# A change to a kernel

A Trainium2 kernel in raw Bass. Each change is traced through the code before it is run; then its result is given, and at the end why.

## The inputs

From the reference program:

~~~python
kernel_name = 'mk_prb_d2_jaxref_r8_f5b2c4'
~~~

The reference program's inputs, by name, type and shape:

~~~text
L0_attn_x: float32 [16, 256, 128]
L0_attn_Wq: float32 [128, 128]
L0_attn_Wk: float32 [128, 128]
L0_attn_Wv: float32 [128, 128]
L0_attn_Wo: float32 [128, 128]
L0_ffn_Wg: float32 [128, 8]
L0_ffn_bg: float32 [8]
L0_ffn_W1: float32 [8, 128, 512]
L0_ffn_b1: float32 [8, 512]
L0_ffn_W2: float32 [8, 512, 128]
L0_ffn_b2: float32 [8, 128]
L1_attn_w_qkv: float32 [128, 384]
L1_attn_w_proj: float32 [128, 128]
L1_attn_b_proj: float32 [128]
L1_ffn_W_r: float32 [128, 128]
L1_ffn_W_k: float32 [128, 128]
L1_ffn_W_v: float32 [128, 128]
L1_ffn_mu_r: float32 [128]
L1_ffn_mu_k: float32 [128]
~~~

## The kernel

This version passes the check below. Parts that the changes do not touch are left out, as marked.

~~~python
from contextlib import ExitStack
import numpy as np
import concourse.bass as bass
from concourse import mybir
P = 128
D = 128
H, DH = 16, 8
B, T = 16, 256
TOK = B * T
NT = TOK // P
GT = 4
NG = NT // GT
NE, HID, TOPK = 8, 512, 2
NC = HID // P
NS = TOK * TOPK // P + NE - 1
EPS_LN, EPS_DEN, EPS_GATE = 1e-5, 1e-6, 1e-8
BIG = 3.0e38
BIAS2, BIASP, NBIAS = NE * HID, NE * HID + NE * D, NE * HID + NE * D + D
CONSTS = {}
_at = 0
for _name, _n in (("ident", P), ("tri_incl", P), ("tri_excl", P), ("ones", P), ("head_block", P),
                  ("iota", P), ("cos", 2 * 2 * P), ("sin", 2 * 2 * P), ("first", NE), ("tile_no", NT),
# ... lines 23 to 25 left out
NCONST = _at
def constant_table():
    c = np.zeros((P, NCONST), np.float32)
    row, col = np.arange(P)[:, None], np.arange(P)[None, :]
    def put(name, a):
        lo, hi = CONSTS[name]
        c[:, lo:hi] = a
# ... lines 33 to 42 left out
    cos = np.tile(np.concatenate([cos, cos], 1), (1, 2 * H))
    sin = np.tile(np.concatenate([sin, -sin], 1), (1, 2 * H))
    put("cos", cos.reshape(2, P, 2 * D).transpose(1, 0, 2).reshape(P, -1))
    put("sin", sin.reshape(2, P, 2 * D).transpose(1, 0, 2).reshape(P, -1))
    put("first", NE - np.arange(NE))
    put("tile_no", 1 + np.arange(NT))
    put("pair_no", 2 * row + np.arange(TOPK))
    put("slot_row", TOK * TOPK + 256 + row + P * np.arange(NS))
    return c
def build(nc, x_in, Wq, Wk, Wv, Wo, Wg, bg, W1, b1, W2, b2, w_qkv, w_proj, b_proj, W_r, W_k, W_v,
          mu_r, mu_k, consts, out):
    f32, bf16, i32 = mybir.dt.float32, mybir.dt.bfloat16, mybir.dt.int32
    ALU, ACT, AX = mybir.AluOpType, mybir.ActivationFunctionType, mybir.AxisListType
    ds = bass.ds
    st = ExitStack()
    def sbuf(name, shape, dt=f32):
        return st.enter_context(nc.sbuf_tensor(name, shape, dt))
    def sem(name):
        return st.enter_context(nc.semaphore(name))
    xn_dram = nc.dram_tensor("xn_rows", (TOK, D), f32, kind="Internal").ap()
    y_dram = nc.dram_tensor("expert_rows", (TOK * TOPK + NS * P, D), f32, kind="Internal").ap()
    cst = sbuf("cst", [P, NCONST])
    def const(name):
        lo, hi = CONSTS[name]
        return cst[:, lo:hi]
    ident = const("ident")
    x_sb = sbuf("x_sb", [P, NT, D])
    xn = [sbuf(f"xn{p}", [P, GT, D]) for p in range(2)]
# ... lines 71 to 111 left out
    pos_lo = sbuf("pos_lo", [P, TOPK, NT])
    pos_hi = sbuf("pos_hi", [P, TOPK, NT])
    hot_lo = [sbuf(f"hot_lo{p}", [P, TOPK * GT, P], bf16) for p in range(2)]
    hot_hi = [sbuf(f"hot_hi{p}", [P, TOPK, GT, NS], bf16) for p in range(2)]
    hot_val = [sbuf(f"hot_val{p}", [P, 2, TOPK, GT, NS], bf16) for p in range(2)]
    cmp8 = sbuf("cmp8", [P, NS, NE])
    tab = sbuf("tab", [P, 4, NS])
    tabi = sbuf("tabi", [P, NS], i32)
    slot_exp = sbuf("slot_exp", [P, NS], i32)
    slot_tok = sbuf("slot_tok", [P, NS], i32)
    slot_dst = sbuf("slot_dst", [P, NS], i32)
    NX = 4
    xg = [sbuf(f"xg{n}", [P, D]) for n in range(NX)]
    ye = [sbuf(f"ye{n}", [P, D]) for n in range(NX)]
    xgT = [sbuf(f"xgT{n}", [P, P]) for n in range(2)]
    hid = [sbuf(f"hid{n}", [P, HID]) for n in range(2)]
    hidT = [sbuf(f"hidT{n}", [P, NC, P]) for n in range(2)]
    outer = [rope_a[p][:, :, :].rearrange("p a b -> p (a b)") for p in range(2)]
    cq = rope_b[0][:, :, :].rearrange("p a b -> p (a b)")
    cqk = rope_b[1][:, 0, 0:D]
    num = rope_b[1][:, 0, D:2 * D]
    y_tok = rope_b[1][:, 1, 0:D]
    yT0 = rope_b[1][:, 1, D:2 * D]
    den = rope_b[1][:, 2, 0:H]
    rden = rope_b[1][:, 2, H:2 * H]
    ps = [st.enter_context(nc.psum_tensor(f"bank{n}", [P, 512], f32)) for n in range(8)]
    for n in range(8):
        ps[n] = ps[n][:, :]
# ... lines 140 to 152 left out
    ropeb_ready, ropea_ready, rot_ready, phi_parts, phi_ready = (
        sem("ropeb_ready"), sem("ropea_ready"), sem("rot_ready"), sem("phi_parts"), sem("phi_ready"))
    xg_in = [sem(f"xg_in{n}") for n in range(NX)]
    xgT_ps, xgT_ready, up_ps, gelu_ready = sem("xgT_ps"), sem("xgT_ready"), sem("up_ps"), sem("gelu_ready")
    hT_ps, hT_ready, down_ps, ye_ready = sem("hT_ps"), sem("hT_ready"), sem("down_ps"), sem("ye_ready")
    ye_out = [sem(f"ye_out{n}") for n in range(NX)]
    outer_ready, cum_ps, cq_ready, num_ready, y_ready = (
        sem("outer_ready"), sem("cum_ps"), sem("cq_ready"), sem("num_ready"), sem("y_ready"))
    den_ready, rden_ready, yT_ps, yT_ready, o_ps, x_attn = (
        sem("den_ready"), sem("rden_ready"), sem("yT_ps"), sem("yT_ready"), sem("o_ps"), sem("x_attn"))
    ITS = NG // 2
    def after_first(it):
        return not (isinstance(it, int) and it == 0)
    def wait_alone(v, s, value):
        v.wait_ge(s, value)
        nc.vector.memset(scrap[:, :], 0.0)
    def norm1_vector(v, it):
# ... lines 170 to 178 left out
        for p in range(2):
            g = it * 2 + p
            v.wait_ge(rstd_ready, g + 1)
            if after_first(it):
                v.wait_ge(xT_ps, g - 1)
                v.wait_ge(xn_saved[p], it * 16)
# ... lines 185 to 187 left out
            last.then_inc(xn_ready, 1)
    def rstd_pool(pool, g, p):
        pool.wait_ge(ln_mv, g + 1)
        nc.gpsimd.tensor_tensor(ve[p][:, :], mv[p][:, :, 1], eps_ln[:, :], ALU.add).then_inc(ve_ready, 1)
        pool.wait_ge(ve_ready, g + 1)
        nc.gpsimd.tensor_tensor(rstd[p][:, :], ve[p][:, :], mhalf[:, :],
                                ALU.pow).then_inc(rstd_ready, 1)
    def norm1_tensor(pe, it):
        for p in range(2):
            g = it * 2 + p
            pe.wait_ge(xn_ready, g + 1)
            if after_first(it):
                pe.wait_ge(xT_ready, g - 1)
            for k in range(GT):
                last = nc.tensor.transpose(ps[p][:, k * P:(k + 1) * P], xn[p][:, k, :], ident)
            last.then_inc(xT_ps, 1)
            pe.wait_ge(xT_ready, g + 1)
            if after_first(it):
                pe.wait_ge(lg_ready, g - 1)
            for k in range(GT):
                last = nc.tensor.matmul(ps[2 + p][:, k * NE:(k + 1) * NE], xT[p][:, k, :], wg_sb[:, :],
                                        start=True, stop=True)
            last.then_inc(lg_ps, 1)
            for k in range(GT):
                if after_first(it) or p:
                    pe.wait_ge(qkv_raw, g * GT + k - (GT - 1))
                nc.tensor.matmul(ps[4 + k][:, 0:3 * D], xT[p][:, k, :],
                                 wT[:, 0:3, :].rearrange("p a b -> p (a b)"), start=True, stop=True
                                 ).then_inc(qkv_ps, 1)
    def norm1_scalar(act, it):
        for p in range(2):
            g = it * 2 + p
            act.wait_ge(xT_ps, g + 1)
            if after_first(it):
                act.wait_ge(qkv_ps, (g - 1) * GT)
            nc.scalar.copy(xT[p][:, :, :].rearrange("p a b -> p (a b)"), ps[p]).then_inc(xT_ready, 1)
            act.wait_ge(lg_ps, g + 1)
            nc.scalar.copy(lg[:, ds(g * GT, GT), :].rearrange("p a e -> p (a e)"),
                           ps[2 + p][:, 0:GT * NE]).then_inc(lg_ready, 1)
            for k in range(GT):
                act.wait_ge(qkv_ps, g * GT + k + 1)
                nc.scalar.copy(qkv3[:, ds(g * GT + k, 1), :].rearrange("p a c -> p (a c)"),
                               ps[4 + k][:, 0:3 * D]).then_inc(qkv_raw, 1)
    def gather(pool, j):
        n = j % NX
        if j >= NX:
            pool.wait_ge(xgT_ps, j - NX + 1)
        pool.indirect_dma_start(out=xg[n][:, :], out_offset=None, in_=xn_dram,
                                in_offset=bass.IndirectOffsetOnAxis(ap=slot_tok[:, j:j + 1], axis=0)
                                ).then_inc(xg_in[n], 16)
    def scatter(pool, j):
        n = j % NX
        pool.wait_ge(ye_ready, j + 1)
        pool.indirect_dma_start(out=y_dram, out_offset=bass.IndirectOffsetOnAxis(ap=slot_dst[:, j:j + 1], axis=0),
                                in_=ye[n][:, :], in_offset=None).then_inc(ye_out[n], 16)
    def slot(base, s):
        return base + s
    def xg_transpose(pe, base, s):
        j, n = slot(base, s), s % NX
        q = s // NX
        pe.wait_ge(xg_in[n], (base // NX + q + 1) * 16)
        if not (isinstance(j, int) and j < 1):
            pe.wait_ge(xgT_ready, j)
        nc.tensor.transpose(ps[6][:, 0:P], xg[n][:, :], ident).then_inc(xgT_ps, 1)
    def up(pe, base, s, e):
        j, p = slot(base, s), s % 2
        pe.wait_ge(xgT_ready, j + 1)
        if not (isinstance(j, int) and j < 2):
            pe.wait_ge(gelu_ready, j - 1)
        nc.tensor.matmul(ps[3 + p], xgT[p][:, :], w1_sb[:, ds(e, 1), :], start=True, stop=False)
        nc.tensor.matmul(ps[3 + p], ones_bf[0:3, :], bias3[:, ds(e * HID, HID)],
                         start=False, stop=True).then_inc(up_ps, 1)
    def down(pe, base, s, e):
        j, p = slot(base, s), s % 2
        pe.wait_ge(gelu_ready, j + 1)
        if not (isinstance(j, int) and j < 1):
            pe.wait_ge(hT_ready, j)
        for c in range(NC):
            last = nc.tensor.transpose(ps[5][:, c * P:(c + 1) * P], hid[p][:, c * P:(c + 1) * P], ident)
        last.then_inc(hT_ps, 1)
        pe.wait_ge(hT_ready, j + 1)
        if not (isinstance(j, int) and j < 1):
            pe.wait_ge(ye_ready, j)
        y = ps[7][:, 0:D]
        nc.tensor.matmul(y, ones_bf[0:3, :], bias3[:, ds(e * D + BIAS2, D)], start=True, stop=False)
        for c in range(NC):
            last = nc.tensor.matmul(y, hidT[p][:, c, :], w2_sb[:, ds(e * NC + c, 1), :],
                                    start=False, stop=(c == NC - 1))
        last.then_inc(down_ps, 1)
    def expert_scalar(act, base, s):
        j, p, n = slot(base, s), s % 2, s % NX
        xgT_copy(act, base, s + 2)
        gelu(act, base, s + 1)
        act.wait_ge(down_ps, j + 1)
        if not (isinstance(j, int) and j < NX):
            act.wait_ge(ye_out[n], (base // NX) * 16)
        nc.scalar.copy(ye[n][:, :], ps[7][:, 0:D]).then_inc(ye_ready, 1)
    def xgT_copy(act, base, s):
        j, p = slot(base, s), s % 2
        act.wait_ge(xgT_ps, j + 1)
        if not (isinstance(j, int) and j < 2):
            act.wait_ge(up_ps, j - 1)
        nc.scalar.copy(xgT[p][:, :], ps[6][:, 0:P]).then_inc(xgT_ready, 1)
    def gelu(act, base, s):
        j, p = slot(base, s), s % 2
        act.wait_ge(up_ps, j + 1)
        if not (isinstance(j, int) and j < 2):
            act.wait_ge(hT_ps, j - 1)
        nc.scalar.activation(hid[p][:, :], ps[3 + p], ACT.Gelu_apprx_tanh).then_inc(gelu_ready, 1)
    def hidT_copy(v, base, s):
        j, p = slot(base, s), s % 2
        v.wait_ge(hT_ps, j + 1)
        if not (isinstance(j, int) and j < 2):
            v.wait_ge(down_ps, j - 1)
        nc.vector.tensor_copy(hidT[p][:, :, :].rearrange("p a b -> p (a b)"), ps[5]).then_inc(hT_ready, 1)
    def attn_outer(v, b, r):
        i = b * 2 + r
        k = qkv3[:, ds(i, 1), D:2 * D].rearrange("p a (h d) -> p (a h) d", d=DH)
        vv = qkv3[:, ds(i, 1), 2 * D:3 * D].rearrange("p a (h e) -> p (a h) e", e=DH)
        if not (isinstance(b, int) and b == 0):
            v.wait_ge(cum_ps, b * 2)
        nc.vector.tensor_tensor(outer[r].rearrange("p (h d e) -> p h d e", d=DH, e=DH),
                                k.unsqueeze(3).broadcast_to([P, H, DH, DH]),
                                vv.unsqueeze(2).broadcast_to([P, H, DH, DH]), ALU.mult).then_inc(outer_ready, 1)
    def attn_cumsum(pe, b, r):
        i = b * 2 + r
        pe.wait_ge(outer_ready, i + 1)
        if not (isinstance(i, int) and i == 0):
            pe.wait_ge(cq_ready, i * 2)
            pe.wait_ge(x_attn, i)
        for half in range(2):
            cols = slice(half * 512, half * 512 + 512)
            nc.tensor.matmul(ps[half], const("tri_incl"), outer[r][:, cols], start=True, stop=(r == 0))
            if r:
                nc.tensor.matmul(ps[half], const("ones"), outer[0][:, cols], start=False, stop=True)
        last = nc.tensor.matmul(ps[2][:, 0:D], const("tri_incl"), qkv3[:, ds(i, 1), D:2 * D],
                                start=True, stop=(r == 0))
        if r:
            last = nc.tensor.matmul(ps[2][:, 0:D], const("ones"), qkv3[:, ds(i - 1, 1), D:2 * D],
                                    start=False, stop=True)
        last.then_inc(cum_ps, 1)
    def attn_apply(v, b, r):
        i = b * 2 + r
        q = qkv3[:, ds(i, 1), 0:D].rearrange("p a c -> p (a c)")
        v.wait_ge(cum_ps, i + 1)
        nc.vector.tensor_tensor(cqk, ps[2][:, 0:D], q, ALU.mult).then_inc(cq_ready, 1)
        for half in range(2):
            last = nc.vector.tensor_tensor(
                cq[:, half * 512:half * 512 + 512].rearrange("p (c e) -> p c e", e=DH),
                ps[half].rearrange("p (c e) -> p c e", e=DH),
                qkv3[:, ds(i, 1), half * 64:half * 64 + 64].rearrange("p a c -> p (a c)").unsqueeze(2).broadcast_to([P, 64, DH]),
                ALU.mult)
        last.then_inc(cq_ready, 1)
        v.wait_ge(cq_ready, i * 2 + 1)
        nc.vector.tensor_reduce(den, cqk.rearrange("p (h d) -> p h d", d=DH), AX.X, ALU.add).then_inc(den_ready, 1)
        v.wait_ge(den_ready, i * 2 + 1)
        nc.vector.tensor_scalar(den, den, EPS_DEN, None, ALU.max).then_inc(den_ready, 1)
        v.wait_ge(den_ready, i * 2 + 2)
        nc.vector.reciprocal(rden, den).then_inc(rden_ready, 1)
        v.wait_ge(cq_ready, i * 2 + 2)
        nc.vector.tensor_reduce(num.rearrange("p (h e) -> p h e", e=DH),
                                cq.rearrange("p (h d e) -> p h e d", d=DH, e=DH), AX.X, ALU.add).then_inc(num_ready, 1)
        v.wait_ge(num_ready, i + 1)
        v.wait_ge(rden_ready, i + 1)
        if not (isinstance(i, int) and i == 0):
            v.wait_ge(yT_ps, i)
        nc.vector.tensor_tensor(y_tok.rearrange("p (h e) -> p h e", e=DH), num.rearrange("p (h e) -> p h e", e=DH),
                                rden.unsqueeze(2).broadcast_to([P, H, DH]), ALU.mult).then_inc(y_ready, 1)
    def attn_project(pe, i):
        pe.wait_ge(y_ready, i + 1)
        nc.tensor.transpose(ps[2][:, P:2 * P], y_tok, ident).then_inc(yT_ps, 1)
        pe.wait_ge(yT_ready, i + 1)
        nc.tensor.matmul(ps[2][:, 2 * P:3 * P], yT0, wT[:, 3, :], start=True, stop=True).then_inc(o_ps, 1)
    def attn_yT(act, i):
        act.wait_ge(yT_ps, i + 1)
        if not (isinstance(i, int) and i == 0):
            act.wait_ge(o_ps, i)
        nc.scalar.copy(yT0, ps[2][:, P:2 * P]).then_inc(yT_ready, 1)
    def attn_add(v, i):
        v.wait_ge(o_ps, i + 1)
        xi = x_sb[:, ds(i, 1), :].rearrange("p a c -> p (a c)")
        nc.vector.tensor_tensor(xi, ps[2][:, 2 * P:3 * P], xi, ALU.add).then_inc(x_attn, 1)
    at = [0]
    def view(n):
        at[0] += n
        return qkv[:, at[0] - n:at[0]]
    GP = GT * P
# ... lines 375 to 402 left out
    def late(g):
        return not isinstance(g, int)
    def load_y(sp, it, p):
        g = it * 2 + p
        if late(it):
            sp.wait_ge(x1_ready, g - 1)
        sp.dma_start(ymoe[p].rearrange("p (n c) -> p n c", n=GT),
                     y_dram[0:TOK * TOPK, :].rearrange("(n p k) d -> p n (k d)", p=P, k=TOPK)[:, ds(g * GT, GT), :]
                     ).then_inc(y_in[p], 16)
    def front_vector(v, it, p):
        g = it * 2 + p
        v.wait_ge(y_in[p], (it + 1) * 16)
        for k in range(TOPK):
            for n in range(GT):
                xi = x_sb[:, ds(g * GT + n, 1), :].rearrange("p a c -> p (a c)")
                last = nc.vector.scalar_tensor_tensor(
                    out=xi, in0=ymoe[p][:, (n * TOPK + k) * D:(n * TOPK + k + 1) * D],
                    scalar=sel[k][:, ds(g * GT + n, 1)], in1=xi, op0=ALU.mult, op1=ALU.add)
            last.then_inc(x1_part if k == 0 else x1_ready, 1)
            wait_alone(v, x1_part if k == 0 else x1_ready, g + 1)
        for n in range(GT):
            last = nc.vector.bn_stats(stats[p][:, n, :], x_sb[:, ds(g * GT + n, 1), :])
# ... lines 425 to 429 left out
    def norm2_vector(v, it, p):
        g = it * 2 + p
        v.wait_ge(rstd2_ready, g + 1)
        if late(it):
            v.wait_ge(xT2_ps, g - 1)
        for n in range(GT):
            last = nc.vector.tensor_scalar(xn[p][:, n, :], x_sb[:, ds(g * GT + n, 1), :].rearrange("p a c -> p (a c)"),
                                           mv[p][:, n, 0:1], rstd[p][:, n:n + 1], ALU.subtract, ALU.mult)
        last.then_inc(xn2_ready, 1)
    def xT2_of(p):
        return xT2[p].rearrange("p (b t) -> p b t", t=T + 1)
    def mix_vector(v, it, p):
        g = it * 2 + p
        v.wait_ge(mu_x, g + 1)
        for m in range(2):
            t = mix_t[p][m].rearrange("p (b t) -> p b t", t=T)
            last = nc.vector.scalar_tensor_tensor(out=t, in0=xT2_of(p)[:, :, 0:T], scalar=one_mu[:, m:m + 1],
                                                  in1=t, op0=ALU.mult, op1=ALU.add)
        last.then_inc(mixed, 1)
    def back_vector(v, it, p):
# ... lines 450 to 456 left out
        v.wait_ge(kf_ps, g + 1)
        nc.vector.tensor_scalar(k_act, ps[5], 0.0, None, ALU.max).then_inc(kact_ready, 1)
        v.wait_ge(kact_ready, g * 2 + 1)
        nc.vector.tensor_tensor(k_act, k_act, k_act, ALU.mult).then_inc(kact_ready, 1)
        v.wait_ge(er_ready, g + 1)
        nc.vector.tensor_scalar(sig, e_r, 1.0, None, ALU.add).then_inc(sig_parts, 1)
        v.wait_ge(KV_ps, g + 1)
        for b in range(2):
# ... lines 465 to 485 left out
    def front_scalar(act, it, p):
        g = it * 2 + p
        act.wait_ge(xT2_ps, g + 1)
        if late(it):
            act.wait_ge(kv_ps, g - 1)
            act.wait_ge(mixed, g - 1)
        nc.scalar.copy(xT2_of(p)[:, :, 1:T + 1], ps[7].rearrange("p (b t) -> p b t", t=T)).then_inc(xT2_ready, 1)
        act.wait_ge(xT2_ready, g + 1)
        if late(it):
            act.wait_ge(kf_ps, g - 1)
        for m in range(2):
            last = nc.scalar.activation(mix_t[p][m].rearrange("p (b t) -> p b t", t=T), xT2_of(p)[:, :, 1:T + 1],
                                        ACT.Copy, scale=mu[:, m:m + 1])
        last.then_inc(mu_x, 1)
# ... lines 500 to 523 left out
        nc.scalar.activation(e_r, ps[4], ACT.Exp, scale=-1.0).then_inc(er_ready, 1)
    def front_tensor(pe, it, p):
        g = it * 2 + p
        pe.wait_ge(xn2_ready, g + 1)
        if late(it) or p:
            pe.wait_ge(xT2_ready, g)
        for n in range(GT):
            last = nc.tensor.transpose(ps[7][:, n * P:(n + 1) * P], xn[p][:, n, :], ident)
        last.then_inc(xT2_ps, 1)
    def back_tensor(pe, it, p):
# ... lines 534 to 543 left out
        if notfirst:
            pe.wait_ge(yT1_ready, g)
        nc.tensor.matmul(ps[1], wqkv2[:, 0:D], xT2_of(p)[:, :, 1:T + 1], start=True, stop=True).then_inc(q_ps, 1)
        pe.wait_ge(mixed, g + 1)
        if notfirst:
# ... lines 549 to 553 left out
        if notfirst:
            pe.wait_ge(kact_ready, g * 2 - 1)
        nc.tensor.matmul(ps[5], wT[:, 5, :], mix_t[p][1], start=True, stop=True).then_inc(kf_ps, 1)
        pe.wait_ge(phik_ready, g + 1)
        pe.wait_ge(v_ready, g + 1)
# ... lines 559 to 579 left out
        for n in range(GT):
            o = ps[3][:, n * P:(n + 1) * P]
            nc.tensor.matmul(o, yT1[:, n * P:(n + 1) * P], wproj[:, :], start=True, stop=False)
            last = nc.tensor.matmul(o, ones_bf[0:3, :], bias3[:, BIASP:BIASP + D], start=False, stop=True)
        last.then_inc(pr_ps, 1)
    def rstd2(pool, it, p):
        g = it * 2 + p
        pool.wait_ge(ln2_mv, g + 1)
        nc.gpsimd.tensor_tensor(ve[p][:, :], mv[p][:, :, 1], eps_ln[:, :], ALU.add).then_inc(ve2_ready, 1)
        pool.wait_ge(ve2_ready, g + 1)
        nc.gpsimd.tensor_tensor(rstd[p][:, :], ve[p][:, :], mhalf[:, :], ALU.pow).then_inc(rstd2_ready, 1)
    NFULL = NT // 2
    SPI = 4
    TAIL = NS - NFULL * SPI
    with nc.Block() as block:
        @block.sync
        def _(sp):
# ... lines 597 to 602 left out
            def save(it):
                for p in range(2):
                    g = it * 2 + p
                    sp.wait_ge(xn_ready, g + 1)
                    sp.dma_start(xn_dram.rearrange("(n p) d -> p n d", p=P)[:, ds(g * GT, GT), :], xn[p][:, :, :]
                                 ).then_inc(xn_saved[p], 16)
            save(0)
            with sp.Fori(1, ITS) as it:
                save(it)
            for n in range(NX):
                sp.wait_ge(ye_out[n], 16 * len(range(n, NS, NX)))
            load_y(sp, 0, 0)
            load_y(sp, 0, 1)
            def save_out(it, p):
                g = it * 2 + p
                sp.wait_ge(res_ready, g + 1)
                sp.dma_start(out.rearrange("b t d -> (b t) d").rearrange("(n p) d -> p n d", p=P)[:, ds(g * GT, GT), :],
                             res[p].rearrange("p (n d) -> p n d", n=GT)).then_inc(out_done[p], 16)
            with sp.Fori(1, ITS) as it:
                for p in range(2):
                    load_y(sp, it, p)
# ... lines 624 to 628 left out
        def _(act):
# ... lines 630 to 641 left out
            act.wait_ge(wT_ps, 1)
            nc.scalar.copy(wT[:, 0:4, :].rearrange("p a b -> p (a b)"), ps[4]).then_inc(wT_ready, 1)
            nc.scalar.copy(wT[:, 4:7, :].rearrange("p a b -> p (a b)"), ps[5][:, 0:3 * P]).then_inc(wT_ready, 1)
            act.wait_ge(bias_split, 5)
            for n in range(3):
# ... lines 647 to 649 left out
            norm1_scalar(act, 0)
            with act.Fori(1, ITS) as it:
                norm1_scalar(act, it)
            act.wait_ge(gate_in, 1)
            nc.scalar.activation(rt[3][:, :, :], rt[3][:, :, :], ACT.Exp).then_inc(gate_exp, 1)
            def phi(it):
                for p in range(2):
                    g = it * 2 + p
                    act.wait_ge(rot_ready, g + 1)
                    nc.scalar.activation(rope_b[p][:, :, :], rope_a[p][:, :, :], ACT.Exp)
                    nc.scalar.activation(rope_a[p][:, :, :], rope_a[p][:, :, :], ACT.Relu).then_inc(phi_parts, 1)
            with act.Fori(0, ITS) as it:
                phi(it)
            xgT_copy(act, 0, 0)
            gelu(act, 0, 0)
            xgT_copy(act, 0, 1)
            def body(b, base):
                for s in range(SPI):
                    expert_scalar(act, base, s)
                    if s % 2:
                        attn_yT(act, b * 2 + s // 2)
            body(0, 0)
            with act.Fori(1, NFULL) as b:
                body(b, b * SPI)
            for j in range(NFULL * SPI, NS):
                if j + 2 < NS:
                    xgT_copy(act, 0, j + 2)
                if j + 1 < NS:
                    gelu(act, 0, j + 1)
                n = j % NX
                act.wait_ge(down_ps, j + 1)
                act.wait_ge(ye_out[n], (j // NX) * 16)
                nc.scalar.copy(ye[n][:, :], ps[7][:, 0:D]).then_inc(ye_ready, 1)
            act.wait_ge(pads, 3)
            front_scalar(act, 0, 0)
            front_scalar(act, 0, 1)
            back_scalar(act, 0, 0)
            back_scalar(act, 0, 1)
            with act.Fori(1, ITS) as it:
                for p in range(2):
                    front_scalar(act, it, p)
                    back_scalar(act, it, p)
        @block.gpsimd
        def _(pool):
            nc.gpsimd.memset(mhalf[:, :], -0.5).then_inc(pool_const, 1)
            nc.gpsimd.memset(eps_ln[:, :], EPS_LN).then_inc(pool_const, 1)
            pool.wait_ge(pool_const, 2)
            def rs(it):
                for p in range(2):
                    rstd_pool(pool, it * 2 + p, p)
            rs(0)
            with pool.Fori(1, ITS) as it:
                rs(it)
            pool.wait_ge(consts_in, 16)
            def sine(it):
                for p in range(2):
                    g = it * 2 + p
                    pool.wait_ge(qkv_raw, g * GT + GT)
                    if after_first(it):
                        pool.wait_ge(phi_ready, g - 1)
                    for n in range(2):
                        last = nc.gpsimd.tensor_tensor(
                            rope_b[p][:, 2 * n:2 * n + 2, :], qkv3[:, ds(g * GT + 2 * n, 2), 0:2 * D],
                            const("sin").rearrange("p (t c) -> p t c", t=2), ALU.mult)
                    last.then_inc(ropeb_ready, 1)
            sine(0)
            with pool.Fori(1, ITS) as it:
                sine(it)
            pool.wait_ge(idx_ready, 2)
            for p in range(2):
                pool.wait_ge(xn_saved[p], 16 * ITS)
            for j in range(2):
                gather(pool, j)
            for j in range(NS):
                if j + 2 < NS:
                    gather(pool, j + 2)
                scatter(pool, j)
            for p in range(2):
                rstd2(pool, 0, p)
            with pool.Fori(1, ITS) as it:
                for p in range(2):
                    rstd2(pool, it, p)
        @block.tensor
        def _(pe):
            pe.wait_ge(consts_in, 16)
            pe.wait_ge(wts_in, 16 * 8)
            for n in range(7):
                last = nc.tensor.transpose(ps[4 + n // 4][:, (n % 4) * P:(n % 4 + 1) * P], w_raw[:, n, :], ident)
            last.then_inc(wT_ps, 1)
            pe.wait_ge(wT_ready, 2)
            norm1_tensor(pe, 0)
            with pe.Fori(1, ITS) as it:
                norm1_tensor(pe, it)
            pe.wait_ge(rank_in, 1)
            flat = "p a e -> p (a e)"
            pe.wait_ge(lg_ready, NG)
            nc.tensor.matmul(ps[0][:, 0:NT * NE], tri_bf[:, :], m_bf[:, :, :].rearrange(flat), start=True, stop=False)
            nc.tensor.matmul(ps[0][:, 0:NT * NE], ones_bf[:, :], cex_bf[:, :, :].rearrange(flat), start=False, stop=True)
            nc.tensor.matmul(ps[1][:, 0:NE], ones_bf[:, :], cin_bf[:, :], start=True, stop=True).then_inc(rank_ps, 1)
            def table(it, first):
                for p in range(2):
                    g = it * 2 + p
                    pe.wait_ge(hot_ready, g + 1)
                    for n in range(TOPK * GT):
                        k, i = n // GT, n % GT
                        last = nc.tensor.matmul(ps[2][:, 0:2 * NS], hot_lo[p][:, n, :], hot_val[p][:, :, k, i, :],
                                                start=(first and p == 0 and n == 0), stop=False, skip_group_check=True)
                    last.then_inc(tab_ps, 1)
            table(0, True)
            with pe.Fori(1, ITS) as it:
                table(it, False)
            pe.wait_ge(exp_ready, 1)
            pe.wait_ge(late_in, 16 * 4)
            pe.wait_ge(bias_rows, 16 * 9)
            pe.wait_ge(idx_ready, 2)
            e_up, e_dn = pe.alloc_register("expert_up"), pe.alloc_register("expert_down")
            def expert(reg, j):
                pe.reg_load(reg, slot_exp[0:1, ds(j, 1)])
                return pe.snap(reg, min_val=0, max_val=NE - 1)
            xg_transpose(pe, 0, 0)
            xg_transpose(pe, 0, 1)
            up(pe, 0, 0, expert(e_up, 0))
            def body(b, base, first):
                for s in range(SPI):
                    xg_transpose(pe, base, s + 2)
                    up(pe, base, s + 1, expert(e_up, base + (s + 1)))
                    if s % 2 == 0:
                        attn_cumsum(pe, b, s // 2)
                    down(pe, base, s, expert(e_dn, base + s))
                    if s % 2:
                        attn_project(pe, b * 2 + s // 2)
            body(0, 0, True)
            with pe.Fori(1, NFULL) as b:
                body(b, b * SPI, False)
            for j in range(NFULL * SPI, NS):
                if j + 2 < NS:
                    xg_transpose(pe, 0, j + 2)
                if j + 1 < NS:
                    up(pe, 0, j + 1, expert(e_up, j + 1))
                down(pe, 0, j, expert(e_dn, j))
            pe.wait_ge(pads, 3)
            front_tensor(pe, 0, 0)
            front_tensor(pe, 0, 1)
            back_tensor(pe, 0, 0)
            back_tensor(pe, 0, 1)
            with pe.Fori(1, ITS) as it:
                for p in range(2):
                    front_tensor(pe, it, p)
                    back_tensor(pe, it, p)
        @block.vector
        def _(v):
            TT, TS, RED = nc.vector.tensor_tensor, nc.vector.tensor_scalar, nc.vector.tensor_reduce
# ... lines 802 to 818 left out
            v.wait_ge(x_rest, 16)
            with v.Fori(1, ITS) as it:
                norm1_vector(v, it)
            n_route = [0]
            def done(ins):
                n_route[0] += 1
                ins.then_inc(route, 1)
                v.wait_ge(route, n_route[0])
            def per_tile(a):
                return a.unsqueeze(2).broadcast_to([P, NT, NE])
            def per_expert(a):
                return a.unsqueeze(1).broadcast_to([P, NT, NE])
            def row(n):
                return r32[:, n, :]
# ... lines 833 to 837 left out
            for k in range(TOPK):
                done(RED(row(k), cur, AX.X, ALU.max))
                done(TT(A3[0], cur, per_tile(row(k)), ALU.is_equal))
                done(TT(A3[0], A3[0], per_expert(const("first")), ALU.mult))
                done(RED(row(2), A3[0], AX.X, ALU.max))
                done(TT(oh[k][:, :, :], per_expert(const("first")), per_tile(row(2)), ALU.is_equal))
                if k == 0:
                    TT(A3[3], logits, per_tile(row(0)), ALU.subtract).then_inc(gate_in, 1)
# ... lines 846 to 857 left out
            v.wait_ge(rank_ps, 1)
            done(TS(e8[:, 0, :], ps[1][:, 0:NE], float(P - 1), None, ALU.add))
            done(nc.vector.tensor_copy(e8i[:, 0, :], e8[:, 0, :]))
            done(TS(e8i[:, 1, :], e8i[:, 0, :], 7, None, ALU.logical_shift_right))
            done(nc.vector.tensor_copy(e8[:, 1, :], e8i[:, 1, :]))
            a_, b2_ = 1, 2
# ... lines 864 to 880 left out
            def onehots(it):
                for p in range(2):
                    g = it * 2 + p
                    if after_first(it):
                        v.wait_ge(tab_ps, g - 1)
                    for n in range(TOPK * GT):
                        k, i = n // GT, n % GT
                        TS(hot_lo[p][:, n, :], iota_bf[:, :], pos_lo[:, k, ds(g * GT + i, 1)], None, ALU.is_equal)
                    for k in range(TOPK):
                        last = TT(hot_hi[p][:, k, :, :], iota_bf[:, 0:NS].unsqueeze(1).broadcast_to([P, GT, NS]),
# ... lines 891 to 893 left out
                    for k in range(TOPK):
                        TT(hot_val[p][:, 0, k, :, :], hot_hi[p][:, k, :, :],
                           const("tile_no")[:, ds(g * GT, GT)].unsqueeze(2).broadcast_to([P, GT, NS]), ALU.mult)
                        last = TS(hot_val[p][:, 1, k, :, :], hot_hi[p][:, k, :, :], const("pair_no")[:, k:k + 1], None, ALU.mult)
                    last.then_inc(hot_ready, 1)
            onehots(0)
            with v.Fori(1, ITS) as it:
                onehots(it)
            done(TT(cmp8[:, :, :], const("iota")[:, 0:NS].unsqueeze(2).broadcast_to([P, NS, NE]),
                    ends.unsqueeze(1).broadcast_to([P, NS, NE]), ALU.is_ge))
            done(RED(tab[:, 0, :], cmp8[:, :, :], AX.X, ALU.add))
            done(TS(tab[:, 0, :], tab[:, 0, :], float(NE - 1), None, ALU.min))
            nc.vector.tensor_copy(slot_exp[:, :], tab[:, 0, :]).then_inc(exp_ready, 1)
            v.wait_ge(tab_ps, NG)
            done(TS(tab[:, 1, :], ps[2][:, 0:NS], float(2 * P), -float(2 * P), ALU.mult, ALU.add))
            TS(tab[:, 3, :], ps[2][:, 0:NS], 0.0, None, ALU.is_equal)
            done(TT(tab[:, 2, :], ps[2][:, NS:2 * NS], tab[:, 1, :], ALU.add))
            done(TT(tab[:, 3, :], tab[:, 3, :], const("slot_row"), ALU.mult))
            done(TT(tab[:, 3, :], tab[:, 3, :], tab[:, 2, :], ALU.add))
            nc.vector.tensor_copy(slot_dst[:, :], tab[:, 3, :]).then_inc(idx_ready, 1)
            done(TS(tab[:, 2, :], tab[:, 2, :], 0.0, None, ALU.max))
            done(nc.vector.tensor_copy(tabi[:, :], tab[:, 2, :]))
            TS(slot_tok[:, :], tabi[:, :], 1, None, ALU.logical_shift_right).then_inc(idx_ready, 1)
            v.wait_ge(gate_exp, 1)
            RED(row(5), A3[3], AX.X, ALU.add)
# ... lines 919 to 929 left out
            def rotary(it):
                for p in range(2):
                    g = it * 2 + p
                    if after_first(it):
                        v.wait_ge(phi_ready, g - 1)
                    for n in range(2):
                        last = TT(rope_a[p][:, 2 * n:2 * n + 2, :], qkv3[:, ds(g * GT + 2 * n, 2), 0:2 * D],
                                  const("cos").rearrange("p (t c) -> p t c", t=2), ALU.mult)
                    last.then_inc(ropea_ready, 1)
                    v.wait_ge(ropea_ready, g + 1)
                    v.wait_ge(ropeb_ready, g + 1)
                    a4 = rope_a[p][:, :, :].rearrange("p n (c f w) -> p (n c) f w", f=2, w=DH // 2)
                    b4 = rope_b[p][:, :, :].rearrange("p n (c f w) -> p (n c) f w", f=2, w=DH // 2)
                    for f in range(2):
                        last = TT(a4[:, :, f, :], a4[:, :, f, :], b4[:, :, 1 - f, :], ALU.add)
                    last.then_inc(rot_ready, 1)
                for p in range(2):
                    g = it * 2 + p
                    v.wait_ge(phi_parts, g + 1)
                    for n in range(2):
                        last = nc.vector.scalar_tensor_tensor(
                            out=qkv3[:, ds(g * GT + 2 * n, 2), 0:2 * D], in0=rope_b[p][:, 2 * n:2 * n + 2, :], scalar=1.0,
                            in1=rope_a[p][:, 2 * n:2 * n + 2, :], op0=ALU.min, op1=ALU.add)
                    last.then_inc(phi_ready, 1)
            v.wait_ge(qkv_raw, NT)
            rotary(0)
            with v.Fori(1, ITS) as it:
                rotary(it)
            v.wait_ge(phi_ready, NG)
            def body(b, base):
                attn_outer(v, b, 0)
                for s in range(SPI):
                    if s % 2 == 1:
                        attn_apply(v, b, s // 2)
                        if s == 1:
                            attn_outer(v, b, 1)
                    hidT_copy(v, base, s)
                    if s % 2 == 1:
                        attn_add(v, b * 2 + s // 2)
            body(0, 0)
            with v.Fori(1, NFULL) as b:
                body(b, b * SPI)
            for j in range(NFULL * SPI, NS):
                hidT_copy(v, 0, j)
            v.wait_ge(x_attn, NT)
            v.wait_ge(o_ps, NT)
            for p in range(2):
                nc.vector.memset(xT2_of(p)[:, :, 0:1], 0.0).then_inc(pads, 1)
            nc.vector.memset(v_aug.rearrange("p (n c) -> p n c", c=D + 1)[:, :, D:D + 1], 1.0).then_inc(pads, 1)
            for p in range(2):
                front_vector(v, 0, p)
            for p in range(2):
                norm2_vector(v, 0, p)
            for p in range(2):
                mix_vector(v, 0, p)
            for p in range(2):
                back_vector(v, 0, p)
            with v.Fori(1, ITS) as it:
                for p in range(2):
                    front_vector(v, it, p)
# ... lines 990 to 993 left out
_INS = ['L0_attn_x', 'L0_attn_Wq', 'L0_attn_Wk', 'L0_attn_Wv', 'L0_attn_Wo', 'L0_ffn_Wg', 'L0_ffn_bg', 'L0_ffn_W1',
        'L0_ffn_b1', 'L0_ffn_W2', 'L0_ffn_b2', 'L1_attn_w_qkv', 'L1_attn_w_proj', 'L1_attn_b_proj', 'L1_ffn_W_r',
        'L1_ffn_W_k', 'L1_ffn_W_v', 'L1_ffn_mu_r', 'L1_ffn_mu_k']
def kernel(**inputs):
    import concourse.bacc as _bacc
    from concourse.bass_utils import run_bass_kernel_spmd as _run
    nc = _bacc.Bacc("TRN2", target_bir_lowering=False, num_devices=1)
    arrays, args = {}, []
    for name in _INS:
        a = np.ascontiguousarray(inputs[name])
        arrays[f"in_{name}"] = a
        args.append(nc.dram_tensor(f"in_{name}", a.shape, mybir.dt.from_np(a.dtype), kind="ExternalInput").ap())
    arrays["in_consts"] = constant_table()
    args.append(nc.dram_tensor("in_consts", (P, NCONST), mybir.dt.float32, kind="ExternalInput").ap())
    out = nc.dram_tensor("out_0", (B, T, D), mybir.dt.float32, kind="ExternalOutput").ap()
# ... lines 1009 to 1012 left out
~~~

## The check

Each version is built for the chip and then run in the instruction-level simulator with its race detector on. The run must end, and the outputs must be finite and agree with the reference within bounds. A version can fail by a data race, a semaphore race, a deadlock, NaN or inf, wrong values, a read of memory that it has not written, or a refusal by the build. The simulator fills memory that was never written with NaN and refuses most reads of bytes that still belong to an earlier tile.

## Change 1, to the kernel above

~~~diff
--- before.py
+++ after.py
@@ -121,6 +121,7 @@
     slot_tok = sbuf("slot_tok", [P, NS], i32)
     slot_dst = sbuf("slot_dst", [P, NS], i32)
     NX = 4
+    AHEAD = 6
     xg = [sbuf(f"xg{n}", [P, D]) for n in range(NX)]
     ye = [sbuf(f"ye{n}", [P, D]) for n in range(NX)]
     xgT = [sbuf(f"xgT{n}", [P, P]) for n in range(2)]
@@ -257,7 +258,7 @@
         nc.tensor.matmul(ps[3 + p], xgT[p][:, :], w1_sb[:, ds(e, 1), :], start=True, stop=False)
         nc.tensor.matmul(ps[3 + p], ones_bf[0:3, :], bias3[:, ds(e * HID, HID)],
                          start=False, stop=True).then_inc(up_ps, 1)
-    def down(pe, base, s, e):
+    def hid_transpose(pe, base, s):
         j, p = slot(base, s), s % 2
         pe.wait_ge(gelu_ready, j + 1)
         if not (isinstance(j, int) and j < 1):
@@ -265,6 +266,8 @@
         for c in range(NC):
             last = nc.tensor.transpose(ps[5][:, c * P:(c + 1) * P], hid[p][:, c * P:(c + 1) * P], ident)
         last.then_inc(hT_ps, 1)
+    def down(pe, base, s, e):
+        j, p = slot(base, s), s % 2
         pe.wait_ge(hT_ready, j + 1)
         if not (isinstance(j, int) and j < 1):
             pe.wait_ge(ye_ready, j)
@@ -274,13 +277,11 @@
             last = nc.tensor.matmul(y, hidT[p][:, c, :], w2_sb[:, ds(e * NC + c, 1), :],
                                     start=False, stop=(c == NC - 1))
         last.then_inc(down_ps, 1)
-    def expert_scalar(act, base, s):
-        j, p, n = slot(base, s), s % 2, s % NX
-        xgT_copy(act, base, s + 2)
-        gelu(act, base, s + 1)
+    def out_copy(act, base, s):
+        j, n = slot(base, s), s % NX
         act.wait_ge(down_ps, j + 1)
         if not (isinstance(j, int) and j < NX):
-            act.wait_ge(ye_out[n], (base // NX) * 16)
+            act.wait_ge(ye_out[n], (base // NX + s // NX) * 16)
         nc.scalar.copy(ye[n][:, :], ps[7][:, 0:D]).then_inc(ye_ready, 1)
     def xgT_copy(act, base, s):
         j, p = slot(base, s), s % 2
@@ -294,12 +295,21 @@
         if not (isinstance(j, int) and j < 2):
             act.wait_ge(hT_ps, j - 1)
         nc.scalar.activation(hid[p][:, :], ps[3 + p], ACT.Gelu_apprx_tanh).then_inc(gelu_ready, 1)
-    def hidT_copy(v, base, s):
+    def hidT_copy(act, base, s):
         j, p = slot(base, s), s % 2
-        v.wait_ge(hT_ps, j + 1)
+        act.wait_ge(hT_ps, j + 1)
         if not (isinstance(j, int) and j < 2):
-            v.wait_ge(down_ps, j - 1)
-        nc.vector.tensor_copy(hidT[p][:, :, :].rearrange("p a b -> p (a b)"), ps[5]).then_inc(hT_ready, 1)
+            act.wait_ge(down_ps, j - 1)
+        nc.scalar.copy(hidT[p][:, :, :].rearrange("p a b -> p (a b)"), ps[5]).then_inc(hT_ready, 1)
+    def expert_scalar(act, base, s, last=NS):
+        if 0 <= s + 3 < last:
+            xgT_copy(act, base, s + 3)
+        if 0 <= s + 2 < last:
+            gelu(act, base, s + 2)
+        if 0 <= s + 1 < last:
+            hidT_copy(act, base, s + 1)
+        if s >= 0:
+            out_copy(act, base, s)
     def attn_outer(v, b, r):
         i = b * 2 + r
         k = qkv3[:, ds(i, 1), D:2 * D].rearrange("p a (h d) -> p (a h) d", d=DH)
@@ -314,7 +324,8 @@
         pe.wait_ge(outer_ready, i + 1)
         if not (isinstance(i, int) and i == 0):
             pe.wait_ge(cq_ready, i * 2)
-            pe.wait_ge(x_attn, i)
+        if not (isinstance(i, int) and i < 2):
+            pe.wait_ge(x_attn, i - 1)
         for half in range(2):
             cols = slice(half * 512, half * 512 + 512)
             nc.tensor.matmul(ps[half], const("tri_incl"), outer[r][:, cols], start=True, stop=(r == 0))
@@ -338,6 +349,7 @@
                 qkv3[:, ds(i, 1), half * 64:half * 64 + 64].rearrange("p a c -> p (a c)").unsqueeze(2).broadcast_to([P, 64, DH]),
                 ALU.mult)
         last.then_inc(cq_ready, 1)
+    def attn_divide(v, i):
         v.wait_ge(cq_ready, i * 2 + 1)
         nc.vector.tensor_reduce(den, cqk.rearrange("p (h d) -> p h d", d=DH), AX.X, ALU.add).then_inc(den_ready, 1)
         v.wait_ge(den_ready, i * 2 + 1)
@@ -353,9 +365,12 @@
             v.wait_ge(yT_ps, i)
         nc.vector.tensor_tensor(y_tok.rearrange("p (h e) -> p h e", e=DH), num.rearrange("p (h e) -> p h e", e=DH),
                                 rden.unsqueeze(2).broadcast_to([P, H, DH]), ALU.mult).then_inc(y_ready, 1)
+    def attn_transpose(pe, i):
+        pe.wait_ge(y_ready, i + 1)
+        if not (isinstance(i, int) and i == NT - 1):
+            pe.wait_ge(cq_ready, i * 2 + 3)
+        nc.tensor.transpose(ps[2][:, P:2 * P], y_tok, ident).then_inc(yT_ps, 1)
     def attn_project(pe, i):
-        pe.wait_ge(y_ready, i + 1)
-        nc.tensor.transpose(ps[2][:, P:2 * P], y_tok, ident).then_inc(yT_ps, 1)
         pe.wait_ge(yT_ready, i + 1)
         nc.tensor.matmul(ps[2][:, 2 * P:3 * P], yT0, wT[:, 3, :], start=True, stop=True).then_inc(o_ps, 1)
     def attn_yT(act, i):
@@ -660,26 +675,19 @@
                     nc.scalar.activation(rope_a[p][:, :, :], rope_a[p][:, :, :], ACT.Relu).then_inc(phi_parts, 1)
             with act.Fori(0, ITS) as it:
                 phi(it)
-            xgT_copy(act, 0, 0)
-            gelu(act, 0, 0)
-            xgT_copy(act, 0, 1)
+            for s in range(-3, 0):
+                expert_scalar(act, 0, s)
             def body(b, base):
                 for s in range(SPI):
                     expert_scalar(act, base, s)
-                    if s % 2:
-                        attn_yT(act, b * 2 + s // 2)
+                    if s % 2 and after_first(b * 2 + s // 2):
+                        attn_yT(act, b * 2 + s // 2 - 1)
             body(0, 0)
             with act.Fori(1, NFULL) as b:
                 body(b, b * SPI)
+            attn_yT(act, NT - 1)
             for j in range(NFULL * SPI, NS):
-                if j + 2 < NS:
-                    xgT_copy(act, 0, j + 2)
-                if j + 1 < NS:
-                    gelu(act, 0, j + 1)
-                n = j % NX
-                act.wait_ge(down_ps, j + 1)
-                act.wait_ge(ye_out[n], (j // NX) * 16)
-                nc.scalar.copy(ye[n][:, :], ps[7][:, 0:D]).then_inc(ye_ready, 1)
+                expert_scalar(act, 0, j)
             act.wait_ge(pads, 3)
             front_scalar(act, 0, 0)
             front_scalar(act, 0, 1)
@@ -718,11 +726,11 @@
             pool.wait_ge(idx_ready, 2)
             for p in range(2):
                 pool.wait_ge(xn_saved[p], 16 * ITS)
-            for j in range(2):
+            for j in range(AHEAD):
                 gather(pool, j)
             for j in range(NS):
-                if j + 2 < NS:
-                    gather(pool, j + 2)
+                if j + AHEAD < NS:
+                    gather(pool, j + AHEAD)
                 scatter(pool, j)
             for p in range(2):
                 rstd2(pool, 0, p)
@@ -766,27 +774,37 @@
             def expert(reg, j):
                 pe.reg_load(reg, slot_exp[0:1, ds(j, 1)])
                 return pe.snap(reg, min_val=0, max_val=NE - 1)
-            xg_transpose(pe, 0, 0)
-            xg_transpose(pe, 0, 1)
-            up(pe, 0, 0, expert(e_up, 0))
-            def body(b, base, first):
+            def expert_tensor(base, s, last=NS, between=None):
+                if 0 <= s + 3 < last:
+                    xg_transpose(pe, base, s + 3)
+                if 0 <= s + 2 < last:
+                    up(pe, base, s + 2, expert(e_up, base + (s + 2)))
+                if 0 <= s + 1 < last:
+                    hid_transpose(pe, base, s + 1)
+                if between:
+                    between()
+                if s >= 0:
+                    down(pe, base, s, expert(e_dn, base + s))
+            def body(b, base):
                 for s in range(SPI):
-                    xg_transpose(pe, base, s + 2)
-                    up(pe, base, s + 1, expert(e_up, base + (s + 1)))
+                    i = b * 2 + s // 2
                     if s % 2 == 0:
-                        attn_cumsum(pe, b, s // 2)
-                    down(pe, base, s, expert(e_dn, base + s))
-                    if s % 2:
-                        attn_project(pe, b * 2 + s // 2)
-            body(0, 0, True)
+                        expert_tensor(base, s, between=lambda: attn_cumsum(pe, b, s // 2))
+                    elif after_first(i):
+                        attn_transpose(pe, i - 1)
+                        expert_tensor(base, s)
+                        attn_project(pe, i - 1)
+                    else:
+                        expert_tensor(base, s)
+            for s in range(-3, 0):
+                expert_tensor(0, s)
+            body(0, 0)
             with pe.Fori(1, NFULL) as b:
-                body(b, b * SPI, False)
+                body(b, b * SPI)
+            attn_transpose(pe, NT - 1)
+            attn_project(pe, NT - 1)
             for j in range(NFULL * SPI, NS):
-                if j + 2 < NS:
-                    xg_transpose(pe, 0, j + 2)
-                if j + 1 < NS:
-                    up(pe, 0, j + 1, expert(e_up, j + 1))
-                down(pe, 0, j, expert(e_dn, j))
+                expert_tensor(0, j)
             pe.wait_ge(pads, 3)
             front_tensor(pe, 0, 0)
             front_tensor(pe, 0, 1)
@@ -956,21 +974,23 @@
             with v.Fori(1, ITS) as it:
                 rotary(it)
             v.wait_ge(phi_ready, NG)
-            def body(b, base):
-                attn_outer(v, b, 0)
-                for s in range(SPI):
-                    if s % 2 == 1:
-                        attn_apply(v, b, s // 2)
-                        if s == 1:
-                            attn_outer(v, b, 1)
-                    hidT_copy(v, base, s)
-                    if s % 2 == 1:
-                        attn_add(v, b * 2 + s // 2)
-            body(0, 0)
-            with v.Fori(1, NFULL) as b:
-                body(b, b * SPI)
-            for j in range(NFULL * SPI, NS):
-                hidT_copy(v, 0, j)
+            def tile(b, r, last=False):
+                i = b * 2 + r
+                attn_apply(v, b, r)
+                if not last:
+                    attn_outer(v, b + r, 1 - r)
+                attn_divide(v, i)
+                if after_first(i):
+                    attn_add(v, i - 1)
+            attn_outer(v, 0, 0)
+            for r in range(2):
+                tile(0, r)
+            with v.Fori(1, NFULL - 1) as b:
+                for r in range(2):
+                    tile(b, r)
+            tile(NFULL - 1, 0)
+            tile(NFULL - 1, 1, last=True)
+            attn_add(v, NT - 1)
             v.wait_ge(x_attn, NT)
             v.wait_ge(o_ps, NT)
             for p in range(2):
~~~

### Trace

1. Hunks in order.
- `AHEAD = 6` is new, beside `NX = 4`.
- `down` splits into `hid_transpose` (hid, bank 5, hT_ps) and `down` (hidT, bank 7, down_ps).
- `expert_scalar` splits out `out_copy` (bank 7, ye, ye_out, ye_ready).
- `hidT_copy` moves to ACT (bank 5, hidT, hT_ready). A new `expert_scalar` runs depths s+3, s+2, s+1, s.
- `attn_cumsum` now waits for x_attn >= i-1 instead of i (banks 0, 1, 2).
- `attn_apply` ends early; the rest becomes `attn_divide` (den, num, y_tok).
- `attn_transpose` leaves `attn_project` (bank 2 columns 128:256, yT_ps) and adds a cq_ready wait except for the last tile.
- ACT, Pool and PE loops: deeper prologue, gathers six ahead, projection one tile late.
- Vector loop: `tile`, with `attn_add` one tile late.

2. Gather depth: six gathers over four xg slots. Does gather 4 overwrite slot 0 early? `pool.wait_ge(xgT_ps, j - NX + 1)` gives xgT_ps >= 1 for j=4 and >= 2 for j=5. PE transposes 0 and 1 come in prologue steps s=-3 and -2 and need only gathers 0 and 1. In Pool's loop, gather j+6 waits for xgT_ps >= j+3, supplied by PE step j-1. That step needs ye from earlier slots only, so scatter j, issued after it, is not needed. The last gather is 70 (NS = 64+7 = 71). On xg_in[n], gather j+4 is issued only after transpose j, which itself waited for the earlier count of 16, so the counts do not mix. This closes.

3. Expert pipeline, middle step s, slots relative to base.
- PE: transpose s+3 needs xgT_ready >= s+3. `up` s+2 needs xgT_ready >= s+3 and gelu_ready >= s+1. `hid_transpose` s+1 needs gelu_ready >= s+2 and hT_ready >= s+1. `down` s needs hT_ready >= s+1 and ye_ready >= s.
- ACT: copy s+3 needs xgT_ps >= s+4 and up_ps >= s+2. Gelu s+2 needs up_ps >= s+3 and hT_ps >= s+1. hidT copy s+1 needs hT_ps >= s+2 and down_ps >= s. `out_copy` s needs down_ps >= s+1.
Every PE wait names ACT step s-1, and every ACT wait names PE step s or earlier, so no cycle forms. Each reuse is covered: bank 6 by the copy of s+2, xgT by `up` s+1, banks 3 and 4 by gelu s, hid by `hid_transpose` s, bank 5 by the copy of s, hidT by `down` s-1, bank 7 by `out_copy` s-1.

4. Indices at the ends. In the body s+3 reaches 6: q = 6//4 = 1 and n = 2, so the wait is (base//4 + 2)*16, right for slot base+6. The last body reaches slot 63+3 = 66, below 71. In the tail, base 0 and s=64 give `out_copy` n=0 and ye_out[0] >= 256, sixteen scatters, matching slots 0,4,...,60. The guard `0 <= s + 3 < last` stops at 70. In the prologue, s=-3 does only slot 0's transpose and copy. ACT reading bank 5 into SBUF is a legal operand pair.

5. Vector tile order: apply(i), outer(i+1), divide(i), add(i-1). Is outer(i+1) safe on the rope_a buffer? For r=0 it writes outer[1], with cum_ps >= 2b where b is not 0; cumsum(2b-1) has then read it. For r=1 it is `attn_outer(v, b + 1, 0)`, waiting for cum_ps >= 2b+2, so cumsum(2b+1), which reads outer[0] with the ones matrix, is done. Then cq and cqk: divide(i) waits for den_ready and num_ready before finishing, so apply(i+1) writes after both reads. y_tok is held by yT_ps >= i. This closes.

6. Deadlock in the attention chain. On PE, at the odd step of tile i, `attn_transpose(i-1)` waits for cq_ready >= 2i+1, the cqk product of apply(i). That needs cumsum(i), issued at the even step before. cumsum(i) needs outer(i), from tile(i-1), and x_attn >= i-1, which is add(i-2) at the end of tile(i-1); add(i-2) needs project(i-2), already issued at tile i-1's odd step. For i=1: transpose(0) needs cq_ready >= 3, and cumsum(1) has no x_attn wait. No cycle.

7. Bank 2 in the steady state. It holds cqk sums in 0:128, the transpose in 128:256 and the projection in 256:384. The PSUM page of the Trainium skill says that two engines in the same bank and quadrant at once raise an error, at disjoint columns too. For a middle tile i=10: does transpose(10) meet add(9)? PE issued cumsum(11) earlier, and that waited for `x_attn, i - 1` = 10, so add(9) is complete. apply(11)'s read is covered by cq_ready >= 23. yT(9)'s read is covered because project(9) waited for yT_ready >= 10. Also project(10), writing 256:384, follows the same cumsum(11), so it cannot overwrite what add(9) reads. The protection of add(i-1) thus comes from cumsum(i+1), not from a wait in transpose or project themselves.

8. The last tile, NT-1 = 31. There is no cumsum(32). The last cumsum is 31, which waited for x_attn >= 30, meaning add(29). What orders add(30) before transpose(31) and project(31)? PE's tail of the last body is:
`attn_transpose(pe, i - 1)` with 30, expert step, `attn_project(pe, i - 1)` with 30, then after the loop `attn_transpose(pe, NT - 1)` and `attn_project(pe, NT - 1)`.
Transpose(31) waits for y_ready >= 32; the cq_ready wait is skipped by `i == NT - 1`. On Vector, `tile(NFULL - 1, 1, last=True)` issues apply(31), divide(31), then add(30). y_ready reaches 32 in divide(31), ahead of add(30) in Vector's queue. So that wait proves nothing about add(30).

9. Other possible links. project(31) waits for yT_ready >= 32. ACT's yT(31) waits for yT_ps >= 32 and o_ps >= 31; neither is signalled by Vector after add(30). add(30) itself waits for o_ps >= 31, set by project(30), then reads `ps[2][:, 2 * P:3 * P]` and sets x_attn to 31. No PE or ACT wait in this interval asks for x_attn >= 31. Vector's later `v.wait_ge(x_attn, NT)` holds Vector only.

10. Timing of the gap. divide(31)'s last product waits for yT_ps >= 31, given by transpose(30), before the whole expert step of slot 63. So y_ready = 32 can already stand when project(30) finishes. PE then goes straight into transpose(31), writing bank 2, while o_ps = 31 releases add(30)'s read of bank 2. Beyond that, project(31) writes columns 256:384, the very bytes that add(30) reads, with only ACT's copy between them and no ordering from Vector. yT(31)'s ACT read of bank 2 is likewise unordered with add(30).

11. Remaining places. yT0 is guarded by o_ps >= i. Registers e_up and e_dn are loaded before each use on the same engine, and slot_exp is covered by exp_ready. Scatter and ye: `out_copy` waits for the scatter four slots back. None of these adds a fault. The left-out back_* and front_* lines do not lie between add(30) and project(31) on the engines concerned.

12. Weighing. Steps 2 to 7 close, so the run should proceed through the 32 tiles without a hang. Step 8 leaves add(30)'s read of bank 2 unordered with transpose(31) and project(31), the latter on identical bytes. The missing order is structural on every schedule, and the bank overlap in step 10 is likely in time. The values may well come out right, but the race detector is expected to report a data race on bank 2 at the last attention tile.

Verdict before the run: it fails with a data race (chance of passing: 8 in 100).

### Result

The version failed with a data race.

~~~text
PsumBankConflict: PSUM bank conflict (core 0): DVE READ(bank2) and the earlier PE WRITE(bank2) both use PSUM bank 2, partitions 0-31, and nothing orders them: the earlier instruction is PE instruction #1156 and engine DVE is only synchronized with PE instructions through #1155.
Prior Instruction I-2329 :  PE Matmult wait:S[y_ready]>=32 out=[dt.float32@bank2_set+128:[[512, 128], [1, 128]]] in=[dt.float32@cst_set:[[1905, 128], [1, 128]], dt.float32@rope_b1_set+256:[[1024, 128], [1, 128]]] start_tensor_calc=True stop_tensor_calc=True is_transpose=True tile_size=(128, 128) tile_position=(0, 0)  update:S[yT_ps]++1
Current Instruction I-3808 : DVE TensorTensor wait:S[o_ps]>=31 out=[dt.float32@x_sb_set+3840:[[4096, 128], [1, 128]]] in=[dt.float32@bank2_set+256:[[512, 128], [1, 128]], dt.float32@x_sb_set+3840:[[4096, 128], [1, 128]]] op=AluOpType.add  update:S[x_attn]++1
~~~

## Trying a fix

Step 8: the PE Matmult waiting `y_ready`>=32, #1156, is transpose(31); the DVE TensorTensor waiting `o_ps`>=31 is add(30), synchronized only through #1155. The skipped branch in `attn_transpose` must wait for `x_attn` >= 31, covering project(31) as well; earlier tiles get this order from the next `attn_cumsum`.

~~~diff
--- before.py
+++ after.py
@@ -370,4 +370,6 @@
         if not (isinstance(i, int) and i == NT - 1):
             pe.wait_ge(cq_ready, i * 2 + 3)
+        else:
+            pe.wait_ge(x_attn, i)
         nc.tensor.transpose(ps[2][:, P:2 * P], y_tok, ident).then_inc(yT_ps, 1)
     def attn_project(pe, i):
~~~

With i = 31 the new branch holds transpose(31) until add(30) has raised `x_attn` to 31, so project(31) and yT(31) follow that read too. add(30) needs only project(30), issued earlier on PE, so no cycle arises. The remaining risk is the second half: Vector now reaches the `pads` memsets without waiting for the expert tail, and the buffers behind them are partly left out. That weighs less than the closed fault. Chance of passing: 86 in 100.

The patched version passed the check.

The run confirms that the wait closes the reported pair, and the check found no second fault, at the `pads` memsets either, whose buffers rest partly on left-out lines; the patched version was not run on a chip. The patch cures the fault. It adds one wait on PE, which holds transpose(31) and all that PE issues after it until add(30) is done. `pe.wait_ge(x_attn, NT - 1)` after the loop, before `attn_transpose(pe, NT - 1)`, would be the same order.

## Why change 1 failed

The deciding rule goes by bank and quadrant: the two accesses conflict although their columns are disjoint. It comes from the check and from the Trainium skill's PSUM page, by which a chip would raise an error and may return wrong reads if the accesses overlap in time. Before the change, cumsum(31) waited for `x_attn` >= 31, which covered add(30) ahead of everything that PE issued for tile 31.

The trace in hindsight. The verdict before the run was right. Step 8 decided it, and step 9 closed the other links.

One sentence of step 3 is too narrow: "Every PE wait names ACT step s-1" does not hold for the `gelu_ready` wait of `up` s+2, which asks for s+1, the gelu of slot s, done in ACT step s-2. An earlier step only helps, so no cycle forms.

The checker reports the pair by missing order, so step 10's timing was not needed for the failure. Step 10's other two pairs, project(31) and ACT's yT(31) read against add(30), are unordered by the code as well, but the message names neither. The patched version orders both, since they follow transpose(31). Actual overlap on a chip stays untested.

To carry over. When a software-pipelined change delays a PSUM read by one tile and relies on the next tile's wait to protect it, check the last tile, which has no next one. Compare PSUM accesses of two different engines by bank and quadrant, not by columns.
